# A change to a kernel

A Trainium2 kernel in raw Bass. Each change is traced through the code before it is run; then its result is given, and at the end why.

## The inputs

From the reference program:

~~~python
kernel_name = 'mk_flamingo_gated_d1_seqx_r4_e1a205'
~~~

The reference program's inputs, by name, type and shape:

~~~text
x: float32 [128, 128, 256]
ctx_1024: float32 [128, 128, 256]
g_xattn: float32 [1]
g_ffn: float32 [1]
L0_xattn_wq: float32 [256, 256]
L0_xattn_wk: float32 [256, 256]
L0_xattn_wv: float32 [256, 256]
L0_xattn_wo_w: float32 [256, 256]
L0_xattn_wo_b: float32 [256]
L0_ffn_w_router: float32 [256, 16]
L0_ffn_w_fc: float32 [16, 256, 128]
L0_ffn_w_gate: float32 [16, 256, 128]
L0_ffn_w_proj: float32 [16, 128, 256]
~~~

## The kernel

This version passes the check below. Parts that the changes do not touch are left out, as marked.

~~~python
from contextlib import ExitStack
import numpy as np
import concourse.bass as bass
from concourse import mybir
F32 = mybir.dt.float32
F32R = mybir.dt.float32r
BF16 = mybir.dt.bfloat16
ALU = mybir.AluOpType
ACT = mybir.ActivationFunctionType
AX_X = mybir.AxisListType.X
P = 128
SEQS, SEQ, DIM = 128, 128, 256
HEADS = 16
DK = DIM // HEADS
WINDOW = 64
KC = DIM // P
PAIRS = SEQS // 2
UNITS = 8
EXPERTS, TOPK, HID = 16, 2, 128
CAP = TOPK * SEQ // EXPERTS
SLOTS = EXPERTS * CAP
GROUP = P // CAP
GROUPS = SEQS // GROUP
EPS = 1e-5
FAR = float(2.0 ** 100)
GONE = 1000.0
def wait_for(eng, sem, value):
    if isinstance(value, int) and value <= 0:
        return
    eng.wait_ge(sem, value)
class Pair:
    def __init__(self, i, c):
        self.i, self.c = i, c
    def __add__(self, d):
        return Pair(self.i, self.c + d)
    def __sub__(self, d):
        return Pair(self.i, self.c - d)
    @property
    def n(self):
        return self.i * 2 + self.c
    @property
    def par(self):
        return self.c % 2
    @property
    def half(self):
        return self.i + self.c // 2
    @property
    def real(self):
        return not isinstance(self.i, int) or 0 <= self.i * 2 + self.c < PAIRS
    def landed(self):
        return (self.half + 1) * 16
def attention_block(nc, ctx, T, D):
    def sb(name, shape, dt=F32):
        return ctx.enter_context(nc.sbuf_tensor(name, shape, dt))
    def pb(name):
        return ctx.enter_context(nc.psum_tensor(name, [P, 512], F32))
    def sem(name):
        return ctx.enter_context(nc.semaphore(name))
# ... lines 59 to 112 left out
    S = [pb("S0"), pb("S1")]
    PT = [pb("PT0"), pb("PT1")]
    PO = pb("PO")
# ... lines 116 to 124 left out
    M = {n: sem(n) for n in names}
# ... lines 126 to 130 left out
    def run(eng, step):
        for c in range(-3, 2):
            step(Pair(0, c))
        with eng.Fori(1, PAIRS // 2 - 2) as i:
            step(Pair(i, 0))
            step(Pair(i, 1))
        for c in range(PAIRS - 4, PAIRS + 2):
            step(Pair(0, c))
    block = ctx.enter_context(nc.Block())
    @block.sync
    def _(sp):
        for k, name in enumerate(("wq", "wk", "wv", "wo")):
            sp.dma_start(stage[:, k], D[name].rearrange("(k p) e -> p k e", p=P)).then_inc(M["wproj_in"], 16)
        for dst, name in ((cos, "cos"), (sin, "sin"), (band, "band"), (kmask, "kmask"), (ident, "ident")):
            sp.dma_start(dst[:], D[name]).then_inc(M["consts_in"], 16)
        sp.dma_start(wr[:, :, 0:EXPERTS], D["w_router"].rearrange("(k p) e -> p k e", p=P)).then_inc(M["consts_in"], 16)
        sp.dma_start(tb[:], D["wo_b"].partition_broadcast(P)).then_inc(M["consts_in"], 16)
        sp.dma_start(gates[:, 0:1], D["g_xattn"].partition_broadcast(P)).then_inc(M["consts_in"], 16)
        sp.dma_start(gates[:, 1:2], D["g_ffn"].partition_broadcast(P)).then_inc(M["consts_in"], 16)
        half = EXPERTS * 2 * HID
        flat = T["w_in"][:]
        expert_weights = [(flat[:, k * half:(k + 1) * half].rearrange("p (e f n) -> p e f n", e=EXPERTS, f=2)[:, :, f],
                           D[name][:, k * P:(k + 1) * P].rearrange("e c n -> c e n"))
                          for k in range(KC) for f, name in enumerate(("w_gate", "w_fc"))]
        expert_weights.append((flat[:, KC * half:].rearrange("p (e n) -> p e n", e=EXPERTS),
                               D["w_proj"].rearrange("e h c -> h e c")))
        def step(s):
            n = s + 3
            if n.real:
                wait_for(sp, M["xn_done"], (n - 1).n)
                sp.dma_start(x_in_sb[:, n.par], D["x"][bass.ds(n.n * 2, 2)].rearrange("b t c -> t b c")) \
                    .then_inc(x_in[n.par], 16)
            n = s + 2
            if n.real:
                wait_for(sp, M["tc_done"], (n - 1).n)
                sp.dma_start(c_in_sb[:, n.par], D["ctx"][bass.ds(n.n * 2, 2)].rearrange("b t c -> t b c")) \
                    .then_inc(c_in[n.par], 16)
            n = s
            if n.real:
                wait_for(sp, M["xb_done"], (n - 1).n)
                sp.dma_start(xr_sb[:, n.par], D["x"][bass.ds(n.n * 2, 2)].rearrange("b t c -> t b c")) \
                    .then_inc(xr_in[n.par], 16)
            if isinstance(s.i, int) and 0 <= s.c - (PAIRS - 4) < len(expert_weights):
                dst, src = expert_weights[s.c - (PAIRS - 4)]
                sp.dma_start(dst, src).then_inc(T["w_landed"], 16)
            n = s - 2
            if n.real:
                sp.wait_ge(M["x1_done"], (n + 1).n)
                sp.dma_start(D["x1_d"][:, bass.ds(n.n * 2, 2)], x1[:, n.par]).then_inc(x1_out[n.par], 16)
                sp.wait_ge(M["xn2_done"], (n + 1).n)
                sp.dma_start(D["xn2_d"][:, bass.ds(n.n * 2, 2)], xn2[:, n.par]).then_inc(xn2_out[n.par], 16)
        run(sp, step)
        for q in x1_out + xn2_out:
            sp.wait_ge(q, 16 * (PAIRS // 2))
    @block.gpsimd
    def _(pool):
        pool.memset(mhalf[:], -0.5).then_inc(M["setup_pool"], 1)
        pool.memset(v_aug[:, :, :, :, DK:32], 1.0).then_inc(M["setup_pool"], 1)
        pool.wait_ge(M["setup_pool"], 2)
        pool.wait_ge(M["tb_done"], 1)
        def residual(s):
            n = s - 1
            if n.real:
                pool.wait_ge(xr_in[n.par], n.landed())
                wait_for(pool, M["x1_done"], n.n)
                for b in range(2):
                    last = pool.tensor_tensor(xb[:, b], xr_sb[:, n.par, b], tb[:], ALU.add)
                last.then_inc(M["xb_done"], 1)
        def norm(s):
            n = s + 2
            if n.real:
                pool.wait_ge(M["ve_done"], (n + 1).n)
                wait_for(pool, M["xn_done"], n.n)
                pool.tensor_tensor(rstd[:], ve[:], mhalf[:], ALU.pow).then_inc(M["rstd_done"], 1)
                pool.wait_ge(M["rstd_done"], (n + 1).n)
                wait_for(pool, M["tx_done"], n.n)
                pool.sem_inc(M["pool_passed"], 1)
                for b in range(2):
                    last = pool.tensor_scalar(xn[:, b], x_in_sb[:, n.par, b], mv[:, b, 0:1], rstd[:, b:b + 1],
                                              ALU.subtract, ALU.mult)
                last.then_inc(M["xn_done"], 1)
        def rotate(s, which):
            n = s + 1
            if n.real:
                qc, qs, rot, scaled, rotated, split = (
                    (q_cos, q_sin, q_rot, "q_scaled", "q_rotated", ("q_hi_done", "q_lo_done")),
                    (k_cos, k_sin, k_rot, "k_scaled", "k_rotated", ("k_hi_done", "k_lo_done")))[which]
                pool.wait_ge(M[scaled], (n + 1).n)
                for done in split:
                    wait_for(pool, M[done], n.n)
                pool.tensor_tensor(rot[:, 0], qc[:, 0], qs[:, 1], ALU.subtract)
                pool.tensor_tensor(rot[:, 1], qc[:, 1], qs[:, 0], ALU.add).then_inc(M[rotated], 1)
        def step(s):
            residual(s)
            rotate(s, 0)
            norm(s)
            rotate(s, 1)
            n = s + 1
            if n.real:
                pool.wait_ge(M["q_hi_done"], (n + 1).n)
                wait_for(pool, M["scores_done"], (n - 1).n * UNITS)
                pool.wait_ge(M["q_rotated"], (n + 1).n)
                pool.tensor_tensor(q_lo[:, n.par].rearrange("p k b t -> p (k b t)"),
                                   q_rot[:].rearrange("p k t -> p (k t)"),
                                   q_hi[:, n.par].rearrange("p k b t -> p (k b t)").bitcast(F32), ALU.subtract) \
                    .then_inc(M["q_lo_done"], 1)
            n = s - 1
            if n.real:
                pool.wait_ge(M["ve2_done"], (n + 1).n)
                wait_for(pool, M["xn2_done"], n.n)
                pool.tensor_tensor(rstd2[:], ve2[:], mhalf[:], ALU.pow).then_inc(M["rstd2_done"], 1)
        run(pool, step)
    @block.scalar
    def _(act):
# ... lines 245 to 249 left out
        def exp_unit(n, u):
            U = n.n * UNITS + u
            act.wait_ge(M["rowmax_done"], U + 1)
            wait_for(act, M["pt_done"], U - 1)
            for j in range(4):
                last = act.activation(probs[:, u % 2, j], neg_s[:, u % 2, j], ACT.Exp,
                                      bias=neg_max[:, u % 2, j:j + 1], scale=-1.0)
            last.then_inc(M["probs_done"], 1)
        def copy_unit(n, u):
            U = n.n * UNITS + u
            act.wait_ge(M["pt_done"], U + 1)
            wait_for(act, M["pv_done"], U - 1)
            act.activation(probs_t[:, u % 2].rearrange("p j q -> p (j q)"), PT[u % 2][:], ACT.Copy) \
                .then_inc(M["pt_copied"], 1)
        def copy_out_t(n, b):
            act.wait_ge(M["pv_done"], n.n * UNITS + 4 * b + 4)
            wait_for(act, M["o2_done"], n.n * 2 + b - 1)
            act.activation(out_t[:, b].rearrange("p i q -> p (i q)"), PO[:], ACT.Copy).then_inc(M["ot_copied"], 1)
        def step(s):
            for k in range(UNITS):
# ... lines 270 to 285 left out
                if k == 5 and n.real:
# ... lines 287 to 289 left out
                    act.activation(v_aug[:, n.par, :, :, 0:DK].rearrange("p b h d -> p (b h) d"),
                                   F0[:].rearrange("p (h d) -> p h d", d=DK), ACT.Copy).then_inc(M["v_ready"], 1)
                if k == 5 and (s - 1).real:
                    n = s - 1
# ... lines 294 to 305 left out
                if k == 2 and (s - 2).real:
                    n = s - 2
                    act.wait_ge(M["rt_done"], (n + 1).n)
                    wait_for(act, M["lg_done"], n.n)
                    act.activation(lt_sb[:], F2[0:64, 0:SEQ], ACT.Copy).then_inc(M["lt_copied"], 1)
                if k == 2 and (s - 1).real:
                    copy_out_t(s - 1, 1)
                n = s + 1
                if k == 4 and n.real:
                    wait_for(act, M["scores_done"], (n - 1).n * UNITS)
                    act.wait_ge(M["q_rotated"], (n + 1).n)
                    act.activation(q_hi[:, n.par].rearrange("p k b t -> p (k b t)"),
                                   q_rot[:].rearrange("p k t -> p (k t)"), ACT.Copy).then_inc(M["q_hi_done"], 1)
                if k == 5 and n.real:
                    wait_for(act, M["scores_done"], (n - 1).n * UNITS)
# ... lines 321 to 330 left out
    def _(dve):
# ... lines 332 to 335 left out
        dve.tensor_tensor(w_lo[:].rearrange("p a k e -> p (a k e)"), stage[:].rearrange("p a k e -> p (a k e)"),
                          w_hi[:].rearrange("p a k e -> p (a k e)").bitcast(F32), ALU.subtract).then_inc(M["w_split"], 1)
        def row_max(n, u):
            U = n.n * UNITS + u
            dve.wait_ge(M["scores_done"], U + 1)
            wait_for(dve, M["probs_done"], U - 1)
            dve.sem_inc(M["dve_passed"], 1)
            for j in range(4):
                last = dve.tensor_tensor_reduce(neg_s[:, u % 2, j], S[u % 2][:, j * SEQ:(j + 1) * SEQ], band[:],
                                                1.0, 3e38, ALU.add, ALU.min, neg_max[:, u % 2, j:j + 1])
            last.then_inc(M["rowmax_done"], 1)
        def normalise(n, b):
            dve.wait_ge(M["o2_done"], n.n * 2 + b + 1)
            wait_for(dve, M["at_done"], n.n)
            o2 = F2[:].rearrange("p (h d) -> p h d", d=32)
            dve.reciprocal(rden[:, b], o2[:, :, DK]).then_inc(M["rden_done"], 1)
            dve.wait_ge(M["rden_done"], n.n * 2 + b + 1)
            dve.tensor_tensor(att[:, b].rearrange("p (h d) -> p h d", d=DK), o2[:, :, 0:DK],
                              rden[:, b].rearrange("p (h o) -> p h o", o=1).broadcast_to([P, HEADS, DK]), ALU.mult) \
                .then_inc(M["att_done"], 1)
        def input_rest(n, a):
            hi, lo, F = {"xt": (xt_hi, xt_lo, F0), "ct": (ct_hi, ct_lo, F1)}[a]
            dve.wait_ge(M[a + "_hi_done"], (n + 1).n)
            dve.tensor_tensor(lo[:].rearrange("p k b t -> p (k b t)"), F[:],
                              hi[:].rearrange("p k b t -> p (k b t)").bitcast(F32), ALU.subtract) \
                .then_inc(M[a + "_lo_done"], 1)
        def scale(n, a):
            F, qc, qs = {"q": (F0, q_cos, q_sin), "k": (F1, k_cos, k_sin)}[a]
            dve.wait_ge(M[a + "t_done"], (n + 1).n)
            wait_for(dve, M[a + "_rotated"], n.n)
            for dst, table in ((qc, cos), (qs, sin)):
                last = dve.tensor_tensor(
                    dst[:].rearrange("p k (b t) -> p (k b) t", b=2),
                    F[:].rearrange("p (a t) -> p a t", t=SEQ),
                    table[:].rearrange("p (o t) -> p o t", o=1).broadcast_to([P, 4, SEQ]), ALU.mult)
            last.then_inc(M[a + "_scaled"], 1)
        def norm_stats(n):
            dve.wait_ge(x_in[n.par], n.landed())
            for b in range(2):
                last = dve.bn_stats(stats[:, b], x_in_sb[:, n.par, b])
# ... lines 376 to 385 left out
        def key_rest(n):
            dve.wait_ge(M["k_hi_done"], (n + 1).n)
            for e in range(2):
                last = dve.scalar_tensor_tensor(
                    out=k_lo[:, n.par, :, :, e].rearrange("p k b t -> p (k b) t"),
                    in0=k_rot[:].rearrange("p k (b t) -> p (k b) t", b=2), scalar=kmask[:, e:e + 1],
                    in1=k_hi[:, n.par, :, :, e].rearrange("p k b t -> p (k b) t").bitcast(F32),
                    op0=ALU.mult, op1=ALU.subtract)
            last.then_inc(M["k_lo_done"], 1)
        def attention_rest(n):
            dve.wait_ge(M["at_hi_done"], (n + 1).n)
            dve.tensor_tensor(at_lo[:].rearrange("p k b t -> p (k b t)"), F1[:],
                              at_hi[:].rearrange("p k b t -> p (k b t)").bitcast(F32), ALU.subtract) \
                .then_inc(M["at_lo_done"], 1)
        def residual(n):
            dve.wait_ge(M["wo_done"], (n + 1).n)
            dve.wait_ge(M["xb_done"], (n + 1).n)
            wait_for(dve, x1_out[n.par], (n - 2).landed())
            dve.scalar_tensor_tensor(out=x1[:, n.par].rearrange("p b c -> p (b c)"), in0=F0[:],
                                     scalar=gates[:, 2:3], in1=xb[:].rearrange("p b c -> p (b c)"),
                                     op0=ALU.mult, op1=ALU.add).then_inc(M["x1_done"], 1)
        def residual_stats(n):
            dve.wait_ge(M["x1_done"], (n + 1).n)
# ... lines 409 to 419 left out
        def normed2(n):
            dve.wait_ge(M["rstd2_done"], (n + 1).n)
            wait_for(dve, xn2_out[n.par], (n - 2).landed())
            for b in range(2):
                last = dve.tensor_scalar(xn2[:, n.par, b], x1[:, n.par, b], mv2[:, b, 0:1],
                                         rstd2[:, b:b + 1], ALU.subtract, ALU.mult)
            last.then_inc(M["xn2_done"], 1)
        def keep_logits(n):
            dve.wait_ge(M["lg_done"], (n + 1).n)
            dve.tensor_copy(logits[:, bass.ds(n.n * 2, 2), :],
                            F2[:, 256:320].rearrange("p (b e) -> p b e", e=32)[:, :, 0:EXPERTS]) \
                .then_inc(M["logits_done"], 1)
        def step(s):
            for k in range(UNITS):
                if k == 1 and (s + 1).real:
                    input_rest(s + 1, "xt")
                if k == 2 and (s + 1).real:
                    scale(s + 1, "q")
                if k == 4 and (s - 1).real:
                    normalise(s - 1, 1)
                if k == 4 and (s + 1).real:
                    scale(s + 1, "k")
                if k == 7 and (s - 1).real:
                    residual(s - 1)
                if s.real:
                    row_max(s, k)
                if k == 1 and (s - 2).real:
                    normed2(s - 2)
                if k == 1 and (s + 1).real:
                    input_rest(s + 1, "ct")
                if k == 3 and (s - 2).real:
                    keep_logits(s - 2)
                if k == 3 and (s + 2).real:
                    norm_stats(s + 2)
                if k == 5 and (s - 1).real:
                    attention_rest(s - 1)
                if k == 6 and (s + 1).real:
                    key_rest(s + 1)
                if k == 7 and s.real:
                    normalise(s, 0)
                if k == 7 and (s - 1).real:
                    residual_stats(s - 1)
        run(dve, step)
    @block.tensor
    def _(pe):
        pe.wait_ge(M["consts_in"], 16 * 9)
        pe.wait_ge(M["w_split"], 2)
        pe.wait_ge(M["setup_dve"], 1)
        def split_matmul(out, lhs, rhs, first=True, last=True):
            (lh, ll), (rh, rl) = lhs, rhs
            pe.matmul(out, lh, rh, start=first, stop=False)
            pe.matmul(out, ll, rh, start=False, stop=False)
            return pe.matmul(out, lh, rl, start=False, stop=last)
        def scores(n, u):
            b, i = divmod(u, 4)
            U = n.n * UNITS + u
# ... lines 476 to 480 left out
            for m in range(KC):
                last = split_matmul(S[u % 2][:, m * 2 * SEQ:(m + 1) * 2 * SEQ],
                                    [q[rows, n.par, m, b] for q in (q_hi, q_lo)],
                                    [k[rows, n.par, m, b].rearrange("p e t -> p (e t)") for k in (k_hi, k_lo)])
            last.then_inc(M["scores_done"], 1)
        def transpose_unit(n, u):
            U = n.n * UNITS + u
            pe.wait_ge(M["probs_done"], U + 1)
            wait_for(pe, M["pt_copied"], U - 1)
            for j in range(4):
                last = pe.transpose(PT[u % 2][:, j * SEQ:(j + 1) * SEQ], probs[:, u % 2, j], ident[:])
            last.then_inc(M["pt_done"], 1)
        def values_unit(n, u):
            b, i = divmod(u, 4)
            U = n.n * UNITS + u
# ... lines 496 to 505 left out
        def untranspose(n, b):
            pe.wait_ge(M["ot_copied"], n.n * 2 + b + 1)
            for i in range(4):
                last = pe.transpose(F2[:, i * SEQ:(i + 1) * SEQ], out_t[:, b, i], ident[:])
            last.then_inc(M["o2_done"], 1)
        def transposes(F, src):
            for k in range(KC):
                for b in range(2):
                    last = pe.transpose(F[:, (2 * k + b) * SEQ:(2 * k + b + 1) * SEQ], src[:, b, k * P:(k + 1) * P],
                                        ident[:])
            return last
        def project(F, w, hi, lo):
            for m in range(KC):
                for k in range(KC):
                    last = split_matmul(F[:, m * 2 * SEQ:(m + 1) * 2 * SEQ],
                                        [t[:, w, k, m * P:(m + 1) * P] for t in (w_hi, w_lo)],
                                        [t[:, k].rearrange("p b t -> p (b t)") for t in (hi, lo)],
                                        k == 0, k == KC - 1)
            return last
        def apply(F, w, hi, lo):
            for b in range(2):
                for k in range(KC):
                    last = split_matmul(F[:, b * DIM:(b + 1) * DIM], [t[:, k, b] for t in (hi, lo)],
                                        [t[:, w, k] for t in (w_hi, w_lo)], k == 0, k == KC - 1)
            return last
        def inputs_t(n):
            pe.wait_ge(M["xn_done"], (n + 1).n)
            wait_for(pe, M["v_ready"], n.n)
            wait_for(pe, M["x1_done"], (n - 2).n)
            transposes(F0, xn).then_inc(M["tx_done"], 1)
        def context_t(n):
            pe.wait_ge(c_in[n.par], n.landed())
            wait_for(pe, M["k_scaled"], n.n)
            wait_for(pe, M["at_lo_done"], (n - 2).n)
            transposes(F1, c_in_sb[:, n.par]).then_inc(M["tc_done"], 1)
        def normed2_t(n):
            pe.wait_ge(M["xn2_done"], (n + 1).n)
            pe.wait_ge(M["att_done"], (n + 1).n * 2 + 1 if (n + 1).real else 2 * PAIRS)
            transposes(F2, xn2[:, n.par]).then_inc(M["x2t_done"], 1)
        def router(n):
            pe.wait_ge(M["x2t_copied"], (n + 1).n)
            for kk in range(KC):
                for b in range(2):
                    last = pe.matmul(F2[32 * b:32 * b + 32, 0:SEQ], wr[:, kk], x2t[:, kk, b],
                                     start=(kk == 0), stop=(kk == KC - 1))
            last.then_inc(M["rt_done"], 1)
        def logits_t(n):
            pe.wait_ge(M["lt_copied"], (n + 1).n)
            pe.sem_inc(M["pe_passed"], 1)
            pe.transpose(F2[:, 256:320], lt_sb[:], ident[0:64, 0:64]).then_inc(M["lg_done"], 1)
        def input_projection(n, a):
            F, w, hi, lo, t, done = {"q": (F0, 0, xt_hi, xt_lo, "xt", "qt_done"),
                                     "k": (F1, 1, ct_hi, ct_lo, "ct", "kt_done")}[a]
            pe.wait_ge(M[t + "_hi_done"], (n + 1).n)
            pe.wait_ge(M[t + "_lo_done"], (n + 1).n)
            project(F, w, hi, lo).then_inc(M[done], 1)
        def second_untransposed(n):
            wait_for(pe, M["logits_done"], n.n)
            pe.wait_ge(M["att_done"], n.n * 2 + 1)
            untranspose(n, 1)
        def first_untransposed(n):
            wait_for(pe, M["att_done"], n.n * 2)
            untranspose(n, 0)
        def value_projection(n):
            for done in ("ct_hi_done", "ct_lo_done", "q_scaled"):
                pe.wait_ge(M[done], (n + 1).n)
            apply(F0, 2, ct_hi, ct_lo).then_inc(M["v_done"], 1)
        def attention_t(n):
            pe.wait_ge(M["att_done"], n.n * 2 + 2)
            if (n + 2).real:
                pe.wait_ge(M["k_scaled"], (n + 3).n)
            else:
                pe.wait_ge(M["at_lo_done"], n.n)
            transposes(F1, att).then_inc(M["at_done"], 1)
        def output_projection(n):
            pe.wait_ge(M["at_hi_done"], (n + 1).n)
            pe.wait_ge(M["at_lo_done"], (n + 1).n)
            if (n + 2).real:
                pe.wait_ge(M["v_ready"], (n + 3).n)
            else:
                pe.wait_ge(M["x1_done"], n.n)
            apply(F0, 3, at_hi, at_lo).then_inc(M["wo_done"], 1)
        def step(s):
            for k in range(UNITS):
                if k == 0 and (s + 1).real:
                    inputs_t(s + 1)
                if s.real:
                    scores(s, k)
                n, u = (s, k - 2) if k >= 2 else (s - 1, k + UNITS - 2)
                if n.real:
                    transpose_unit(n, u)
                n, u = (s, k - 3) if k >= 3 else (s - 1, k + UNITS - 3)
                if n.real:
                    values_unit(n, u)
                if k == 0 and (s + 1).real:
                    context_t(s + 1)
                if k == 1 and (s + 1).real:
                    input_projection(s + 1, "q")
                if k == 1 and (s - 2).real:
                    normed2_t(s - 2)
                if k == 2 and (s - 2).real:
                    router(s - 2)
                if k == 3 and (s - 2).real:
                    logits_t(s - 2)
                if k == 3 and (s + 1).real:
                    input_projection(s + 1, "k")
                if k == 3 and (s - 1).real:
                    second_untransposed(s - 1)
                if k == 4 and (s + 1).real:
                    value_projection(s + 1)
                if k == 4 and (s - 1).real:
                    attention_t(s - 1)
                if k == 6 and (s - 1).real:
                    output_projection(s - 1)
                if k == 7 and s.real:
                    first_untransposed(s)
        run(pe, step)
def routing_block(nc, ctx, T, D):
    def sb(name, shape, dt=F32):
        return ctx.enter_context(nc.sbuf_tensor(name, shape, dt))
    def sem(name):
        return ctx.enter_context(nc.semaphore(name))
    NB = 32
    BANKS = SEQS // NB
# ... lines 630 to 641 left out
    before = sb("before_b", [P, P], BF16)
    ones = sb("ones_b", [P, P], BF16)
    ranks = [ctx.enter_context(nc.psum_tensor(f"ranks{i}", [P, 512], F32)) for i in range(TOPK * BANKS)]
    logits, gates = T["logits"], T["gates"]
    dispatch_slot, collect_slot, weight = T["dispatch_slot"], T["collect_slot"], T["weight"]
    CH = T["chunks"]
# ... lines 648 to 652 left out
    def per_seq(a):
        return a.rearrange("p (b o) -> p b o", o=1).broadcast_to([P, SEQS, EXPERTS])
    @block.sync
    def _(sp):
        sp.dma_start(rev[:], D["rev"]).then_inc(tables_in, 16)
        sp.dma_start(before_f[:], D["before"]).then_inc(tables_in, 16)
        sp.dma_start(T["iota"][:], D["iota_c"]).then_inc(consts2_in, 16)
        sp.dma_start(T["ident2"][:], D["ident"]).then_inc(consts2_in, 16)
    @block.scalar
    def _(act):
        act.wait_ge(step_done, 2)
        act.activation(scaled[:].rearrange("p b e -> p (b e)"), scaled[:].rearrange("p b e -> p (b e)"), ACT.Exp) \
            .then_inc(exp_done, 1)
        act.wait_ge(T["w_landed"], 16 * (2 * KC + 1))
        for c in range(CH):
            act.activation(w_hi[:, c], w_in[:, c], ACT.Copy).then_inc(heads_done, 1)
    @block.gpsimd
    def _(pool):
        for c in range(CH // 2):
            pool.wait_ge(heads_done, c + 1)
            pool.tensor_tensor(w_lo[:, c], w_in[:, c], w_hi[:, c].bitcast(F32), ALU.subtract).then_inc(rests_pool, 1)
        pool.wait_ge(rests_pool, CH // 2)
        pool.wait_ge(consts2_in, 32)
    @block.tensor
    def _(pe):
        pe.wait_ge(tables_done, 2)
        pe.wait_ge(step_done, 10)
        for c in range(BANKS):
            one = chosen[:, 0, c * NB:(c + 1) * NB].rearrange("p b e -> p (b e)")
            pe.matmul(ranks[c][:, 0:NB * EXPERTS], before[:], one, start=True, stop=True)
            pe.matmul(ranks[BANKS + c][:, 0:NB * EXPERTS], ones[:], one, start=True, stop=False)
        pe.wait_ge(step_done, 16)
        for c in range(BANKS):
            two = chosen[:, 1, c * NB:(c + 1) * NB].rearrange("p b e -> p (b e)")
            last = pe.matmul(ranks[BANKS + c][:, 0:NB * EXPERTS], before[:], two, start=False, stop=True)
        last.then_inc(ranks_done, 1)
    @block.vector
    def _(dve):
        count = [0]
        def then(instruction):
            count[0] += 1
            instruction.then_inc(step_done, 1)
            dve.wait_ge(step_done, count[0])
        dve.memset(ones[:], 1.0).then_inc(tables_done, 1)
        dve.wait_ge(tables_in, 32)
        dve.tensor_copy(before[:], before_f[:]).then_inc(tables_done, 1)
        then(dve.tensor_reduce(row[:, 0], logits[:], AX_X, ALU.max))
        then(dve.tensor_tensor(scaled[:], logits[:], per_seq(row[:, 0]), ALU.subtract))
        dve.wait_ge(exp_done, 1)
        then(dve.tensor_reduce(row[:, 1], scaled[:], AX_X, ALU.add))
        then(dve.reciprocal(row[:, 2], row[:, 1]))
        then(dve.tensor_tensor(scaled[:], scaled[:], per_seq(row[:, 2]), ALU.mult))
        all_rev = rev[:].rearrange("p (o e) -> p o e", o=1).broadcast_to([P, SEQS, EXPERTS])
        for k in range(TOPK):
            then(dve.tensor_reduce(prob[:, k], scaled[:], AX_X, ALU.max))
            then(dve.tensor_tensor(equal[:], scaled[:], per_seq(prob[:, k]), ALU.is_equal))
            then(dve.tensor_tensor(equal[:], equal[:], all_rev, ALU.mult))
            then(dve.tensor_reduce(rev_e[:, k], equal[:], AX_X, ALU.max))
            then(dve.tensor_tensor(chosen[:, k], all_rev, per_seq(rev_e[:, k]), ALU.is_equal))
            if k == 0:
                then(dve.scalar_tensor_tensor(out=scaled[:].rearrange("p b e -> p (b e)"),
                                              in0=chosen[:, 0].rearrange("p b e -> p (b e)"), scalar=-4.0,
                                              in1=scaled[:].rearrange("p b e -> p (b e)"),
                                              op0=ALU.mult, op1=ALU.add))
        then(dve.tensor_scalar(weight[:], prob[:], gates[:, 3:4], 0.5, ALU.mult, ALU.mult))
        dve.wait_ge(ranks_done, 1)
        for k in range(TOPK):
            for c in range(BANKS):
                last = dve.tensor_tensor(equal[:, c * NB:(c + 1) * NB],
                                         ranks[k * BANKS + c][:, 0:NB * EXPERTS].rearrange("p (b e) -> p b e", e=EXPERTS),
                                         chosen[:, k, c * NB:(c + 1) * NB], ALU.mult)
            then(last)
            then(dve.tensor_reduce(rank[:, k], equal[:], AX_X, ALU.add))
        then(dve.tensor_scalar(expert[:], rev_e[:], -1.0, float(EXPERTS), ALU.mult, ALU.add))
        then(dve.tensor_scalar(gone[:], rank[:], CAP - 0.5, GONE, ALU.is_gt, ALU.mult))
        then(dve.tensor_tensor(gone[:], gone[:], rank[:], ALU.add))
        then(dve.scalar_tensor_tensor(out=dispatch_slot[:], in0=expert[:], scalar=float(CAP), in1=gone[:],
                                      op0=ALU.mult, op1=ALU.add))
        then(dve.tensor_scalar(kept[:], rank[:], CAP - 1.0, float(EXPERTS), ALU.min, ALU.mult))
        then(dve.tensor_tensor(collect_slot[:], kept[:], expert[:], ALU.add))
        for c in range(CH // 2, CH):
            dve.wait_ge(heads_done, c + 1)
            last = dve.tensor_tensor(w_lo[:, c], w_in[:, c], w_hi[:, c].bitcast(F32), ALU.subtract)
        last.then_inc(rests_dve, 1)
        dve.wait_ge(rests_dve, 1)
class Unit:
    def __init__(self, i, c):
        self.i, self.c = i + c // 2, c % 2
    def __sub__(self, d):
        return Unit(self.i, self.c - d)
    @property
    def n(self):
        return self.i * 2 + self.c
    @property
    def group(self):
        return self.i // (GROUP // 2)
    @property
    def j(self):
        return self.i % (GROUP // 2) * 2 + self.c
    @property
    def landed(self):
        return (self.i + 1) * 16
def expert_block(nc, ctx, T, D):
    LOAD, PICK, DISPATCH, SPLIT, GATE, HIDDEN, OUTPUT, FETCH, MIX, COLLECT = -14, -12, -10, -2, 0, 2, 4, 12, 14, 16
    def sb(name, shape, dt=F32):
        return ctx.enter_context(nc.sbuf_tensor(name, shape, dt))
    def sem(name):
        return ctx.enter_context(nc.semaphore(name))
    def pb(name):
        return ctx.enter_context(nc.psum_tensor(name, [P, 512], F32))
    x_in_sb = sb("xn2_sb", [P, 2, DIM])
    x_hi = sb("x_hi", [P, 2, DIM], F32R)
    x_lo = sb("x_lo", [P, 2, DIM], F32R)
    pick1 = sb("pick1", [P, 2, SLOTS])
    pick = sb("pick", [P, 2, SLOTS], F32R)
    slots = sb("slots", [P, 2, KC, EXPERTS, GROUP, CAP])
    s_hi = sb("s_hi", [P, 2, KC, 2, P], F32R)
    s_lo = sb("s_lo", [P, 2, KC, 2, P], F32R)
    th = sb("th", [P, 2, 2, HID])
    gated = sb("gated", [P, 2, HID])
    hid = sb("hid", [P, 2, 2, HID])
    h_hi = sb("h_hi", [P, 2, 2, P], F32R)
    h_lo = sb("h_lo", [P, 2, 2, P], F32R)
    eo = sb("eo", [P, 2, 2, DIM])
    e_in = sb("e_in", [P, 2, 2, DIM])
    e_hi = sb("e_hi", [P, 2, 2, DIM], F32R)
    e_lo = sb("e_lo", [P, 2, 2, DIM], F32R)
    mix1 = sb("mix1", [P, SLOTS])
    mix2 = sb("mix2", [P, SLOTS])
    mix = sb("mix", [P, 2, SLOTS])
    m_hi = sb("m_hi", [P, 2, 2, P], F32R)
    m_lo = sb("m_lo", [P, 2, 2, P], F32R)
    xr = sb("xr", [P, 4, DIM])
    y_sb = sb("y_sb", [P, 2, DIM])
    ident, iota = T["ident2"], T["iota"]
    dispatch_slot, collect_slot, weight = T["dispatch_slot"], T["collect_slot"], T["weight"]
    half = EXPERTS * 2 * HID
    w_gu = [T[w][:, 0:KC * half].rearrange("p (k n) -> p k n", k=KC) for w in ("we_hi", "we_lo")]
    w_down = [T[w][:, KC * half:] for w in ("we_hi", "we_lo")]
    names = ("x_hi_done x_lo_done pick1_done pick_done ds_done slots_done s_hi_done s_lo_done gu_done th_done "
             "gated_done hid_done ht_done h_hi_done h_lo_done eo_done eo_copied e_hi_done e_lo_done mix12_done "
             "mix_done mt_done m_hi_done m_lo_done y_done out_done").split()
    M = {n: sem(n) for n in names}
    x_in = [sem("xn2_in0"), sem("xn2_in1")]
    e_landed = [sem("e_in0"), sem("e_in1")]
    x1_in = [sem("x1_in0"), sem("x1_in1")]
    eo_out = [sem("eo_out0"), sem("eo_out1")]
    y_out = [sem("y_out0"), sem("y_out1")]
    DS, HT, EO, MT = pb("DS"), pb("HT"), pb("EOB"), pb("MT")
    Y = [pb("Y0"), pb("Y1")]
    GU = [pb("GU0"), pb("GU1")]
    block = ctx.enter_context(nc.Block())
    def run(eng, step):
        lags = (LOAD, PICK, DISPATCH, SPLIT, GATE, HIDDEN, OUTPUT, FETCH, MIX, COLLECT)
        cuts = sorted({e + x for x in lags for e in (0, 2, SEQS)})
        for a, b in zip(cuts, cuts[1:]):
            def on(lag):
                return lag <= a and b <= SEQS + lag
            if b - a <= 2:
                for u in range(a, b):
                    step(lambda lag: Unit(0, u - lag), on)
            else:
                with eng.Fori((a - LOAD) // 2, (b - LOAD) // 2) as i:
                    for c in range(2):
                        step(lambda lag: Unit(i, c - (lag - LOAD)), on)
    def flat(a):
        return a.rearrange("p a b -> p (a b)")
    @block.sync
    def _(sp):
        def step(unit, on):
            n = unit(LOAD)
            if on(LOAD):
                wait_for(sp, M["x_lo_done"], n.n - 1)
                sp.dma_start(x_in_sb[:, n.c], D["xn2_d"][:, n.n]).then_inc(x_in[n.c], 16)
            n = unit(OUTPUT)
            if on(OUTPUT):
                sp.wait_ge(M["eo_copied"], n.n + 1)
                sp.dma_start(D["eo_d"][bass.ds(n.group * P, P), bass.ds(n.j * 2, 2)], eo[:, n.c]) \
                    .then_inc(eo_out[n.c], 16)
            n = unit(FETCH)
            if on(FETCH):
                for q in eo_out:
                    sp.wait_ge(q, (n.group + 1) * (GROUP // 2) * 16)
                wait_for(sp, M["e_lo_done"], n.n - 1)
                sp.dma_start(e_in[:, n.c], D["eo_d"][bass.ds(n.n * CAP, CAP)]
                             .rearrange("r e c -> (r e) c").rearrange("(h p) c -> p h c", h=2)).then_inc(e_landed[n.c], 16)
                wait_for(sp, M["out_done"], n.n - 3)
                sp.dma_start(xr[:, bass.ds(n.n % 4, 1)], D["x1_d"][:, bass.ds(n.n, 1)]).then_inc(x1_in[n.c], 16)
            n = unit(COLLECT)
            if on(COLLECT):
                sp.wait_ge(M["out_done"], n.n + 1)
                sp.dma_start(D["out"][bass.ds(n.n, 1)].rearrange("b t c -> t b c"), y_sb[:, n.c:n.c + 1]) \
                    .then_inc(y_out[n.c], 16)
        run(sp, step)
        for q in y_out:
            sp.wait_ge(q, 16 * (SEQS // 2))
    @block.gpsimd
    def _(pool):
        def step(unit, on):
            n = unit(PICK)
            if on(PICK):
                pool.wait_ge(M["x_hi_done"], n.n + 1)
                wait_for(pool, M["ds_done"], n.n - 1)
                pool.tensor_tensor(x_lo[:, n.c], x_in_sb[:, n.c], x_hi[:, n.c].bitcast(F32), ALU.subtract) \
                    .then_inc(M["x_lo_done"], 1)
            n = unit(MIX)
            if on(MIX):
                pool.wait_ge(M["e_hi_done"], n.n + 1)
                wait_for(pool, M["y_done"], n.n - 1)
                pool.tensor_tensor(flat(e_lo[:, n.c]), flat(e_in[:, n.c]), flat(e_hi[:, n.c]).bitcast(F32),
                                   ALU.subtract).then_inc(M["e_lo_done"], 1)
            n = unit(SPLIT)
            if on(SPLIT):
                pool.wait_ge(M["s_hi_done"], n.n + 1)
                wait_for(pool, M["gu_done"], n.n - 1)
                src = slots[:, bass.ds(n.group % 2, 1), :, bass.ds(n.j * 2, 2)].rearrange("p o k e b s -> p (o k) e (b s)")
                pool.tensor_tensor(s_lo[:, n.c], src, s_hi[:, n.c].bitcast(F32), ALU.subtract) \
                    .then_inc(M["s_lo_done"], 1)
        run(pool, step)
    @block.scalar
    def _(act):
        def step(unit, on):
            n = unit(DISPATCH)
            if on(DISPATCH):
                act.wait_ge(M["ds_done"], n.n + 1)
                if on(SPLIT):
                    wait_for(act, M["s_lo_done"], n.n - GROUP)
                dst = slots[:, bass.ds(n.group % 2, 1), :, :, bass.ds(n.j, 1)] \
                    .rearrange("p o k e b s -> p (o k) e (b s)")
                act.activation(dst, DS[:].rearrange("p (k e s) -> p k e s", k=KC, s=CAP), ACT.Copy) \
                    .then_inc(M["slots_done"], 1)
            n = unit(PICK)
            if on(PICK):
                act.wait_ge(x_in[n.c], n.landed)
                wait_for(act, M["ds_done"], n.n - 1)
                act.activation(x_hi[:, n.c], x_in_sb[:, n.c], ACT.Copy).then_inc(M["x_hi_done"], 1)
            n = unit(MIX)
            if on(MIX):
                act.wait_ge(M["mt_done"], n.n + 1)
                wait_for(act, M["y_done"], n.n - 1)
                act.activation(flat(m_hi[:, n.c]), MT[:, 0:2 * P], ACT.Copy).then_inc(M["m_hi_done"], 1)
                act.wait_ge(e_landed[n.c], n.landed)
                act.activation(flat(e_hi[:, n.c]), flat(e_in[:, n.c]), ACT.Copy).then_inc(M["e_hi_done"], 1)
            n = unit(OUTPUT)
            if on(OUTPUT):
                act.wait_ge(M["eo_done"], n.n + 1)
                wait_for(act, eo_out[n.c], (n - 2).landed)
                act.activation(flat(eo[:, n.c]), EO[:], ACT.Copy).then_inc(M["eo_copied"], 1)
            n = unit(HIDDEN)
            if on(HIDDEN):
                act.wait_ge(M["ht_done"], n.n + 1)
                wait_for(act, M["eo_done"], n.n - 1)
                act.activation(flat(h_hi[:, n.c]), HT[:, 0:2 * P], ACT.Copy).then_inc(M["h_hi_done"], 1)
            n = unit(SPLIT)
            if on(SPLIT):
                act.wait_ge(M["slots_done"], (n.group + 1) * GROUP)
                wait_for(act, M["gu_done"], n.n - 1)
                src = slots[:, bass.ds(n.group % 2, 1), :, bass.ds(n.j * 2, 2)].rearrange("p o k e b s -> p (o k) e (b s)")
                act.activation(s_hi[:, n.c], src, ACT.Copy).then_inc(M["s_hi_done"], 1)
            n = unit(GATE)
            if on(GATE):
                act.wait_ge(M["gu_done"], n.n + 1)
                wait_for(act, M["gated_done"], n.n - 1)
                act.activation(th[:, n.c], GU[n.c][:].rearrange("p (e f n) -> p e f n", e=2, f=2)[:, :, 0],
                               ACT.Tanh, scale=0.5).then_inc(M["th_done"], 1)
        run(act, step)
    @block.vector
    def _(dve):
        def step(unit, on):
            n = unit(PICK)
            if on(PICK):
                wait_for(dve, M["pick_done"], n.n - 1)
                dve.tensor_scalar(pick1[:, n.c], iota[:], dispatch_slot[:, 0, bass.ds(n.n, 1)], None, ALU.is_equal) \
                    .then_inc(M["pick1_done"], 1)
            n = unit(MIX)
            if on(MIX):
                dve.wait_ge(M["m_hi_done"], n.n + 1)
                wait_for(dve, M["y_done"], n.n - 1)
                dve.tensor_tensor(flat(m_lo[:, n.c]), MT[:, 0:2 * P], flat(m_hi[:, n.c]).bitcast(F32), ALU.subtract) \
                    .then_inc(M["m_lo_done"], 1)
            n = unit(PICK)
            if on(PICK):
                dve.wait_ge(M["pick1_done"], n.n + 1)
                wait_for(dve, M["ds_done"], n.n - 1)
                dve.scalar_tensor_tensor(out=pick[:, n.c], in0=iota[:], scalar=dispatch_slot[:, 1, bass.ds(n.n, 1)],
                                         in1=pick1[:, n.c], op0=ALU.is_equal, op1=ALU.add) \
                    .then_inc(M["pick_done"], 1)
            n = unit(FETCH)
            if on(FETCH):
                wait_for(dve, M["mix_done"], n.n)
                for dst, k in ((mix1, 0), (mix2, 1)):
                    last = dve.tensor_scalar(dst[:], iota[:], collect_slot[:, k, bass.ds(n.n, 1)],
                                             weight[:, k, bass.ds(n.n, 1)], ALU.is_equal, ALU.mult)
                last.then_inc(M["mix12_done"], 1)
            n = unit(COLLECT)
            if on(COLLECT):
                dve.wait_ge(M["y_done"], n.n + 1)
                dve.wait_ge(x1_in[n.c], n.landed)
                wait_for(dve, y_out[n.c], (n - 2).landed)
                dve.tensor_tensor(y_sb[:, n.c:n.c + 1], Y[n.c][:, 0:DIM].rearrange("p (o c) -> p o c", o=1),
                                  xr[:, bass.ds(n.n % 4, 1)], ALU.add).then_inc(M["out_done"], 1)
            n = unit(FETCH)
            if on(FETCH):
                dve.wait_ge(M["mix12_done"], n.n + 1)
                wait_for(dve, M["mt_done"], n.n - 1)
                dve.tensor_tensor(mix[:, n.c], mix1[:], mix2[:], ALU.add).then_inc(M["mix_done"], 1)
            n = unit(HIDDEN)
            if on(HIDDEN):
                dve.wait_ge(M["h_hi_done"], n.n + 1)
                wait_for(dve, M["eo_done"], n.n - 1)
                dve.tensor_tensor(flat(h_lo[:, n.c]), HT[:, 0:2 * P], flat(h_hi[:, n.c]).bitcast(F32), ALU.subtract) \
                    .then_inc(M["h_lo_done"], 1)
            n = unit(GATE)
            if on(GATE):
                gu = GU[n.c][:].rearrange("p (e f n) -> p e f n", e=2, f=2)
                dve.wait_ge(M["th_done"], n.n + 1)
                wait_for(dve, M["hid_done"], n.n)
                dve.scalar_tensor_tensor(out=gated[:], in0=th[:, n.c], scalar=1.0, in1=gu[:, :, 0],
                                         op0=ALU.add, op1=ALU.mult).then_inc(M["gated_done"], 1)
                dve.wait_ge(M["gated_done"], n.n + 1)
                wait_for(dve, M["ht_done"], n.n - 1)
                dve.tensor_tensor(hid[:, n.c], gated[:], gu[:, :, 1], ALU.mult).then_inc(M["hid_done"], 1)
        run(dve, step)
    @block.tensor
    def _(pe):
        def split_matmul(out, lhs, rhs, first=True, last=True):
            (lh, ll), (rh, rl) = lhs, rhs
            pe.matmul(out, lh, rh, start=first, stop=False)
            pe.matmul(out, ll, rh, start=False, stop=False)
            return pe.matmul(out, lh, rl, start=False, stop=last)
        def step(unit, on):
            n = unit(DISPATCH)
            if on(DISPATCH):
                pe.wait_ge(M["pick_done"], n.n + 1)
                pe.wait_ge(M["x_hi_done"], n.n + 1)
                pe.wait_ge(M["x_lo_done"], n.n + 1)
                wait_for(pe, M["slots_done"], n.n)
                for k in range(KC):
                    out = DS[:, k * SLOTS:(k + 1) * SLOTS]
                    pe.matmul(out, x_hi[:, n.c, k * P:(k + 1) * P], pick[:, n.c], start=True, stop=False)
                    last = pe.matmul(out, x_lo[:, n.c, k * P:(k + 1) * P], pick[:, n.c], start=False, stop=True)
                last.then_inc(M["ds_done"], 1)
            n = unit(MIX)
            if on(MIX):
                pe.wait_ge(M["mix_done"], n.n + 1)
                wait_for(pe, M["m_lo_done"], n.n)
                for h in range(2):
                    last = pe.transpose(MT[:, h * P:(h + 1) * P], mix[:, n.c, h * P:(h + 1) * P], ident[:])
                last.then_inc(M["mt_done"], 1)
            n = unit(COLLECT)
            if on(COLLECT):
                for done in ("e_hi_done", "e_lo_done", "m_hi_done", "m_lo_done"):
                    pe.wait_ge(M[done], n.n + 1)
                wait_for(pe, M["out_done"], n.n - 1)
                for h in range(2):
                    last = split_matmul(Y[n.c][:, 0:DIM], [m[:, n.c, h] for m in (m_hi, m_lo)],
                                        [e[:, n.c, h] for e in (e_hi, e_lo)], h == 0, h == 1)
                last.then_inc(M["y_done"], 1)
            n = unit(OUTPUT)
            if on(OUTPUT):
                for done in ("h_hi_done", "h_lo_done"):
                    pe.wait_ge(M[done], n.n + 1)
                wait_for(pe, M["eo_copied"], n.n)
                for e in range(2):
                    last = split_matmul(EO[:, e * DIM:(e + 1) * DIM], [h[:, n.c, e] for h in (h_hi, h_lo)],
                                        [w[:, bass.ds(n.j * (2 * DIM) + e * DIM, DIM)] for w in w_down])
                last.then_inc(M["eo_done"], 1)
            n = unit(HIDDEN)
            if on(HIDDEN):
                pe.wait_ge(M["hid_done"], n.n + 1)
                wait_for(pe, M["h_lo_done"], n.n)
                for e in range(2):
                    last = pe.transpose(HT[:, e * P:(e + 1) * P], hid[:, n.c, e], ident[:])
                last.then_inc(M["ht_done"], 1)
            n = unit(GATE)
            if on(GATE):
                for done in ("s_hi_done", "s_lo_done"):
                    pe.wait_ge(M[done], n.n + 1)
                wait_for(pe, M["hid_done"], n.n - 1)
                for e in range(2):
                    for k in range(KC):
                        last = split_matmul(GU[n.c][:, e * 2 * HID:(e + 1) * 2 * HID],
                                            [t[:, n.c, k, e] for t in (s_hi, s_lo)],
                                            [w[:, k, bass.ds(n.j * (4 * HID) + e * 2 * HID, 2 * HID)] for w in w_gu],
                                            k == 0, k == KC - 1)
                last.then_inc(M["gu_done"], 1)
        run(pe, step)
def flamingo_kernel(nc, D):
    with ExitStack() as outer:
        def sb(name, shape, dt=F32):
            return outer.enter_context(nc.sbuf_tensor(name, shape, dt))
        D["x1_d"] = nc.dram_tensor("x1_d", [P, SEQS, DIM], F32).ap()
        D["xn2_d"] = nc.dram_tensor("xn2_d", [P, SEQS, DIM], F32).ap()
        D["eo_d"] = nc.dram_tensor("eo_d", [SEQS * CAP, EXPERTS, DIM], F32).ap()
        T = {"gates": sb("gates", [P, 4]), "logits": sb("logits", [P, SEQS, EXPERTS])}
        size = KC * EXPERTS * 2 * HID + EXPERTS * DIM
        T["chunks"] = size // 1024
        T["w_landed"] = outer.enter_context(nc.semaphore("w_landed"))
        T["iota"], T["ident2"] = sb("iota_sb", [P, SLOTS]), sb("ident2", [P, P])
        with ExitStack() as ctx:
            T["w_in"] = ctx.enter_context(nc.sbuf_tensor("w_in", [P, size], F32))
# ... lines 1054 to 1062 left out
def kernel(**inputs):
# ... lines 1064 to 1071 left out
    arrays = {
# ... lines 1073 to 1082 left out
        "before": (at[:, None] < at[None, :]).astype(np.float32),
        "iota_c": np.broadcast_to(np.arange(SLOTS, dtype=np.float32), (P, SLOTS)).copy(),
    }
    nc = bacc.Bacc("TRN2", target_bir_lowering=False, num_devices=1)
    D = {n: nc.dram_tensor(n, v.shape, F32, kind="ExternalInput").ap() for n, v in arrays.items()}
    D["out"] = nc.dram_tensor("out", [SEQS, SEQ, DIM], F32, kind="ExternalOutput").ap()
# ... lines 1089 to 1092 left out
~~~

## The check

Each version is built for the chip and then run in the instruction-level simulator with its race detector on. The run must end, and the outputs must be finite and agree with the reference within bounds. A version can fail by a data race, a semaphore race, a deadlock, NaN or inf, wrong values, a read of memory that it has not written, or a refusal by the build. The simulator fills memory that was never written with NaN and refuses most reads of bytes that still belong to an earlier tile.

## Change 1, to the kernel above

~~~diff
--- before.py
+++ after.py
@@ -798,7 +798,9 @@
     x1_in = [sem("x1_in0"), sem("x1_in1")]
     eo_out = [sem("eo_out0"), sem("eo_out1")]
     y_out = [sem("y_out0"), sem("y_out1")]
-    DS, HT, EO, MT = pb("DS"), pb("HT"), pb("EOB"), pb("MT")
+    DS = [pb("DS0"), pb("DS1")]
+    TR, EO = pb("TR"), pb("EOB")
+    HT, MT = TR[:, 0:2 * P], TR[:, 2 * P:4 * P]
     Y = [pb("Y0"), pb("Y1")]
     GU = [pb("GU0"), pb("GU1")]
     block = ctx.enter_context(nc.Block())
@@ -872,15 +874,6 @@
     @block.scalar
     def _(act):
         def step(unit, on):
-            n = unit(DISPATCH)
-            if on(DISPATCH):
-                act.wait_ge(M["ds_done"], n.n + 1)
-                if on(SPLIT):
-                    wait_for(act, M["s_lo_done"], n.n - GROUP)
-                dst = slots[:, bass.ds(n.group % 2, 1), :, :, bass.ds(n.j, 1)] \
-                    .rearrange("p o k e b s -> p (o k) e (b s)")
-                act.activation(dst, DS[:].rearrange("p (k e s) -> p k e s", k=KC, s=CAP), ACT.Copy) \
-                    .then_inc(M["slots_done"], 1)
             n = unit(PICK)
             if on(PICK):
                 act.wait_ge(x_in[n.c], n.landed)
@@ -890,9 +883,18 @@
             if on(MIX):
                 act.wait_ge(M["mt_done"], n.n + 1)
                 wait_for(act, M["y_done"], n.n - 1)
-                act.activation(flat(m_hi[:, n.c]), MT[:, 0:2 * P], ACT.Copy).then_inc(M["m_hi_done"], 1)
+                act.activation(flat(m_hi[:, n.c]), MT, ACT.Copy).then_inc(M["m_hi_done"], 1)
                 act.wait_ge(e_landed[n.c], n.landed)
                 act.activation(flat(e_hi[:, n.c]), flat(e_in[:, n.c]), ACT.Copy).then_inc(M["e_hi_done"], 1)
+            n = unit(DISPATCH)
+            if on(DISPATCH):
+                act.wait_ge(M["ds_done"], n.n + 1)
+                if on(SPLIT):
+                    wait_for(act, M["s_lo_done"], n.n - GROUP)
+                dst = slots[:, bass.ds(n.group % 2, 1), :, :, bass.ds(n.j, 1)] \
+                    .rearrange("p o k e b s -> p (o k) e (b s)")
+                act.activation(dst, DS[n.c][:].rearrange("p (k e s) -> p k e s", k=KC, s=CAP), ACT.Copy) \
+                    .then_inc(M["slots_done"], 1)
             n = unit(OUTPUT)
             if on(OUTPUT):
                 act.wait_ge(M["eo_done"], n.n + 1)
@@ -902,7 +904,7 @@
             if on(HIDDEN):
                 act.wait_ge(M["ht_done"], n.n + 1)
                 wait_for(act, M["eo_done"], n.n - 1)
-                act.activation(flat(h_hi[:, n.c]), HT[:, 0:2 * P], ACT.Copy).then_inc(M["h_hi_done"], 1)
+                act.activation(flat(h_hi[:, n.c]), HT, ACT.Copy).then_inc(M["h_hi_done"], 1)
             n = unit(SPLIT)
             if on(SPLIT):
                 act.wait_ge(M["slots_done"], (n.group + 1) * GROUP)
@@ -928,7 +930,7 @@
             if on(MIX):
                 dve.wait_ge(M["m_hi_done"], n.n + 1)
                 wait_for(dve, M["y_done"], n.n - 1)
-                dve.tensor_tensor(flat(m_lo[:, n.c]), MT[:, 0:2 * P], flat(m_hi[:, n.c]).bitcast(F32), ALU.subtract) \
+                dve.tensor_tensor(flat(m_lo[:, n.c]), MT, flat(m_hi[:, n.c]).bitcast(F32), ALU.subtract) \
                     .then_inc(M["m_lo_done"], 1)
             n = unit(PICK)
             if on(PICK):
@@ -960,7 +962,7 @@
             if on(HIDDEN):
                 dve.wait_ge(M["h_hi_done"], n.n + 1)
                 wait_for(dve, M["eo_done"], n.n - 1)
-                dve.tensor_tensor(flat(h_lo[:, n.c]), HT[:, 0:2 * P], flat(h_hi[:, n.c]).bitcast(F32), ALU.subtract) \
+                dve.tensor_tensor(flat(h_lo[:, n.c]), HT, flat(h_hi[:, n.c]).bitcast(F32), ALU.subtract) \
                     .then_inc(M["h_lo_done"], 1)
             n = unit(GATE)
             if on(GATE):
@@ -986,9 +988,9 @@
                 pe.wait_ge(M["pick_done"], n.n + 1)
                 pe.wait_ge(M["x_hi_done"], n.n + 1)
                 pe.wait_ge(M["x_lo_done"], n.n + 1)
-                wait_for(pe, M["slots_done"], n.n)
+                wait_for(pe, M["slots_done"], n.n - 1)
                 for k in range(KC):
-                    out = DS[:, k * SLOTS:(k + 1) * SLOTS]
+                    out = DS[n.c][:, k * SLOTS:(k + 1) * SLOTS]
                     pe.matmul(out, x_hi[:, n.c, k * P:(k + 1) * P], pick[:, n.c], start=True, stop=False)
                     last = pe.matmul(out, x_lo[:, n.c, k * P:(k + 1) * P], pick[:, n.c], start=False, stop=True)
                 last.then_inc(M["ds_done"], 1)
~~~

### Trace

1. The diff, hunk by hunk.
- Hunk 1: `DS` becomes two banks, `DS0` and `DS1`. `HT` and `MT` become columns 0:256 and 256:512 of one bank `TR`.
- Hunks 2 and 3: the ScalarE DISPATCH copy moves from the head of `step` to behind PICK and MIX and reads `DS[n.c]`. The `m_hi` copy reads `MT`.
- Hunk 4: the `h_hi` copy reads `HT`.
- Hunks 5 and 6: the VectorE `m_lo` and `h_lo` subtractions read `MT` and `HT`.
- Hunk 7: the TensorE dispatch waits for `slots_done >= n.n - 1` and writes `DS[n.c]`.

2. PSUM space and shapes. `DS0`, `DS1`, `TR`, `EOB`, `Y0`, `Y1`, `GU0` and `GU1` are 8 tensors of [128, 512] fp32, 2 KiB per partition each. That is 8 of 8 banks, as before. `MT[:, h * P:(h + 1) * P]` lands on `TR` columns 256:384 and 384:512, and `HT[:, e * P:(e + 1) * P]` on 0:128 and 128:256. The reads are [128, 256], matching `flat(m_hi[:, n.c])` and `flat(h_hi[:, n.c])`. Each VectorE subtraction has one PSUM input. The operands are legal.

3. Unit numbers. At step u the unit of a stage is u − lag. DISPATCH is u+10, PICK u+12, MIX u−14, HIDDEN u−2, OUTPUT u−4, COLLECT u−16. `CAP` = 16, `SLOTS` = 256, `GROUP` = 8.

4. Is `DS[n.c]` overwritten before it is copied? Units 0 and 1 take `DS0` and `DS1`, and `wait_for` skips values −1 and 0. Unit 2 writes `DS0` after `slots_done >= 1`, the copy of unit 0. Unit 50 needs 49, the copy of unit 48. Unit 127 needs 126, the copy of unit 125, same bank. The copy waits for `ds_done >= n.n + 1`, raised by the last matmul; the Trainium skill, "PSUM — Partial Sum Buffer", states that matmuls start and complete in program order. Only the one copy raises `slots_done`. This buffer is closed in both directions.

5. Does the moved ScalarE block deadlock? It carries both its waits along. At step u ScalarE now runs PICK(u+12), MIX(u−14), DISPATCH(u+10).
- PICK needs `ds_done >= u+11`, TensorE's dispatch of unit u+10 in step u. That needs `slots_done >= u+9`, the copy of unit u+8 from ScalarE's step u−2.
- MIX needs `mt_done >= u−13` from TensorE's step u. That needs `mix_done` from VectorE's step u−2 and `m_lo_done >= u−14` from its step u−1.
- The `s_lo_done >= u+2` wait is met by SPLIT of unit u+1 in step u−1.
- SPLIT(u+2) waits for `slots_done >= (n.group + 1) * GROUP`. For unit 0 at u = −2 this is 8, and the copy of unit 7 ran at u = −3.

Every wait points to an earlier step or to an earlier position of the same step, so no cycle forms.

6. The bank `TR`. Byte ranges are disjoint, and per byte range the old waits still hold: `m_lo_done >= n.n` before the `MT` transposes, `h_lo_done >= n.n` before the `HT` transposes. The same skill page states that two different engines on one bank and quadrant at once collide, whether they touch the same bytes or disjoint columns, reads against reads included. All accesses here cover 128 partitions. So each `MT` access must be ordered against each `HT` access of another engine. Both stages are active from u = 14 (MIX unit 0, HIDDEN unit 12) to u = 129.

7. `MT` write of step u against `HT` reads of step u−1, with u = 14. TensorE writes `MT` for unit 0 after `mix_done >= 1`. The `HT` reads of step 13 are unit 11: ScalarE `h_hi`, then VectorE `h_lo`, which raises `h_lo_done` to 12.
- TensorE's waits before this point in step 14 are `pick_done >= 25`, `x_hi_done >= 25`, `x_lo_done >= 25` and `slots_done >= 23`, all from step 12 of the other engines. `mix_done >= 1` is also from step 12.
- TensorE's step 13 ends with GATE(13), which waits for `hid_done >= 12`, unit 11, made in VectorE's step 11. Its `s_hi_done >= 14` is SPLIT of unit 13, from ScalarE's step 11.
- HIDDEN(11) in step 13 waited for `h_lo_done >= 11`, the read of unit 10 only.
- `h_lo_done >= 12` is first waited for at HIDDEN(12), later in step 14.

Nothing orders the `MT` write after the two reads of `HT` unit 11.

8. `HT` write of step u against `MT` reads of step u, with u = 14. TensorE writes `HT` for unit 12 after `hid_done >= 13` and `h_lo_done >= 12`. The `MT` reads of unit 0 follow `mt_done >= 1` and raise `m_hi_done` and `m_lo_done` to 1.
- COLLECT lies between on TensorE, but is off until u = 16. From then on it waits for `m_lo_done >= n.n + 1` with n = u−16, two units behind the MIX unit.
- OUTPUT(10) waits for `h_lo_done >= 11` and `eo_copied >= 10`, both from earlier steps.
- `hid_done >= 13` is from VectorE's step 12, and `h_lo_done >= 12` from its step 13.

None of these covers `m_hi` or `m_lo` of unit 0. For a middle trip, u = 60, TensorE knows `m_lo_done >= 46` from MIX(46), while the reads of unit 46 raise it to 47. The `HT` write of unit 58 is unordered with them. At u = 129 the gap is the same, for units 115 and 127.

9. Reader against reader. ScalarE reads `HT` unit 12 after `ht_done >= 13` and `eo_done >= 11`. VectorE reads `MT` unit 0 after `m_hi_done >= 1`. ScalarE does not wait for `m_lo_done` at all, and step 8 shows that `ht_done >= 13` does not imply it. This is a third unordered pair on `TR`.

10. Values. Transposes in `TR` write whole results and no accumulation group stays open in that bank, so clearing written-bits across halves loses no partial sum. In `DS[n.c]` group k = 0 ends before k = 1 starts. Each half of `TR` is written before its first read, by `mt_done` and `ht_done`. The body of `flamingo_kernel` is partly left out and decides none of these points.

11. Weighing. The double-buffered `DS` is closed by `wait_for(pe, M["slots_done"], n.n - 1)`, and the reordered ScalarE step has no cycle. The shared bank `TR` holds unordered accesses of different engines on every schedule, since no wait links the two halves. The first is at u = 14: the `MT` transposes of unit 0 against the `HT` reads of unit 11, followed by the `HT` write of unit 12 against the `MT` reads of unit 0. The bytes are disjoint, so the finding rests on the bank rule. The forecast is a data race in the form of a PSUM bank conflict on `TR`.

Verdict before the run: it fails with a data race (chance of passing: 12 in 100).

### Result

The version failed with a data race.

~~~text
PsumBankConflict: PSUM bank conflict (core 0): Activation READ(TR) and the earlier PE WRITE(TR) both use PSUM bank 2, partitions 0-31, and nothing orders them: the earlier instruction is PE instruction #12462 and engine Activation is only synchronized with PE instructions through #12444.
Prior Instruction I-8227 :  PE Matmult out=[dt.float32@TR_set+384:[[512, 128], [1, 128]]] in=[dt.float32@ident2_set:[[128, 128], [1, 128]], dt.float32@mix_set+128:[[512, 128], [1, 128]]] start_tensor_calc=True stop_tensor_calc=True is_transpose=True tile_size=(128, 128) tile_position=(0, 0)  update:S[mt_done]++1
Current Instruction I-6066 : ACT Activation wait:S[eo_done]>=10 out=[dt.float32r@h_hi_set+256:[[512, 128], [1, 256]]] in=[dt.float32@TR_set:[[512, 128], [1, 256]], 0, 1, 0] func=ActivationFunctionType.Copy  update:S[h_hi_done]++1
~~~

## Trying a fix

Step 7 found this pair: ScalarE's read of `TR` waits for `eo_done` >= 10, hence `h_hi` of unit 11; PE #12462 is the second `MT` transpose of unit 0, unordered beyond #12444. Steps 8 and 9 require the opposite order too: TensorE must wait for both halves' last readers.

~~~diff
--- before.py
+++ after.py
@@ -999,4 +999,5 @@
                 pe.wait_ge(M["mix_done"], n.n + 1)
                 wait_for(pe, M["m_lo_done"], n.n)
+                pe.wait_ge(M["h_lo_done"], unit(HIDDEN).n if on(HIDDEN) else SEQS)
                 for h in range(2):
                     last = pe.transpose(MT[:, h * P:(h + 1) * P], mix[:, n.c, h * P:(h + 1) * P], ident[:])
@@ -1024,4 +1025,6 @@
                 pe.wait_ge(M["hid_done"], n.n + 1)
                 wait_for(pe, M["h_lo_done"], n.n)
+                if on(MIX):
+                    pe.wait_ge(M["m_lo_done"], unit(MIX).n + 1)
                 for e in range(2):
                     last = pe.transpose(HT[:, e * P:(e + 1) * P], hid[:, n.c, e], ident[:])
~~~

At step u, `MT` writes follow `h_lo` of unit u-3, and `HT` writes follow `m_lo` of unit u-14; each subtraction follows its ScalarE copy, so reader pairs are ordered too. The main risk is deadlock: `m_lo` needs only TensorE's MIX and COLLECT of that step, both before HIDDEN. After step 129 the count stays at 128, which `SEQS` matches. No bank is added, and a pass is likely. Chance of passing: 91 in 100.

The patched version passed the check.

The pass confirms that the two waits added to TensorE order `TR` without a deadlock in the simulator; the patched version was not run on a chip. It cures the fault and keeps the whole change, but gives up overlap of each half's transposes with the other's pending reads. No run tested either wait alone. "`m_lo` needs only TensorE's MIX and COLLECT" is false: ScalarE's PICK, before `m_hi`, also needs that step's DISPATCH, likewise before HIDDEN.

## Why change 1 failed

The deciding rule comes from the Trainium skill, "PSUM — Partial Sum Buffer": two engines on one bank and quadrant at once collide even on disjoint columns. Before the change `HT` and `MT` were separate banks, so waits that each guarded one buffer were enough. A chip would be harmed whenever the accesses overlap: by that page, a `PSUM_COLLISION` error and, mostly, wrong read data (not run).

The trace in hindsight. Step 7 decided it, on the bank rule of step 6.

The result settles the doubt of step 11: disjoint bytes in one bank count as a conflict. Its words "no wait links the two halves" are too broad: by TensorE's own order, MIX's `m_lo_done >= n.n` also puts the later `HT` write behind the `MT` reads of all earlier units, as step 8 uses, and HIDDEN's `h_lo_done >= n.n` puts the next step's `MT` write behind the older `HT` reads. Only the newest reads were left open. It also shows that the build accepts 8 banks and the sliced `HT` and `MT` (step 2). The pairs of steps 8 and 9 follow from the code but were not reported; the patched version orders them. It keeps `TR`, the two `DS` banks and the reordered ScalarE step, which supports steps 4 and 5 in the simulator. None of these points rested on left-out lines.

To carry over. When a change to a kernel with hand-written waits packs two PSUM buffers into one bank, check each access to one buffer against each access to the other by a different engine in the same 32-partition quadrant, reads included, within a step and across steps. Waits written per buffer need not order the bank.
